# Stage A start-up reworked: the second chunk is fetched early into the idle `v` buffer, and the first trip is reordered on every engine

A Trainium2 kernel in raw Bass, reviewed for correctness before it was run.

## The reference

~~~python
import numpy as np
import jax
import jax.numpy as jnp
def _softmax(x, axis=-1):
    return jax.nn.softmax(x, axis=axis)
def _gelu(x):
    return jax.nn.gelu(x, approximate=True)
def _silu(x):
    return jax.nn.silu(x)
def _sigmoid(x):
    return jax.nn.sigmoid(x)
def _layernorm(x, axis=-1, eps=1e-05):
    m = jnp.mean(x, axis=axis, keepdims=True)
    v = jnp.var(x, axis=axis, keepdims=True)
    return (x - m) / jnp.sqrt(v + eps)
def _scatter_add(tgt, idx, src, axis=0):
    return tgt.at[idx].add(src)
def _segment_sum(src, seg, n):
    return jax.ops.segment_sum(src, seg, n)
kernel_name = 'mk_macaron_d1_jaxref_r4_12f82f'
def setup_inputs(seed: int=0):
    np.random.seed(seed)
    _w = jnp.asarray
    def _L0_attn_setup():
        import jax, jax.numpy as jnp
        import numpy as np
        import math
        B, T, E, H = (4, 512, 256, 16)
        D = E // H
        rng = jax.random.key(seed)
        k1, k2, k3, k4, k5 = jax.random.split(rng, 5)
        scale_w = 1.0 / math.sqrt(E)
        return {'query': jax.random.normal(k1, (B, T, E), jnp.float32), 'key': jax.random.normal(k2, (B, T, E), jnp.float32), 'value': jax.random.normal(k3, (B, T, E), jnp.float32), 'in_proj_weight': jax.random.normal(k4, (3 * E, E), jnp.float32) * scale_w, 'out_proj_weight': jax.random.normal(k5, (E, E), jnp.float32) * scale_w}
    _L0_attn_in = _L0_attn_setup()
    def _L0_ffn_setup():
        import jax, jax.numpy as jnp
        import numpy as np
        E = 8
        K = 2
        D = 256
        B, N = (4, 1024)
        DC = 128
        key = jax.random.key(seed)
        ks = jax.random.split(key, 6)
        x = jax.random.normal(ks[0], (B, N, D), jnp.float32)
        cond = jax.random.normal(ks[1], (B, N, DC), jnp.float32)
        mask = jnp.ones((B, N), jnp.float32)
        W_shared = jax.random.normal(ks[2], (D, D), jnp.float32) * 0.02
        W_expert = jax.random.normal(ks[3], (D, D), jnp.float32) * 0.02
        W_gate = jax.random.normal(ks[4], (D, E - 1), jnp.float32) * 0.02
        bias = jnp.zeros((D,), jnp.float32)
        return dict(x=x, cond=cond, mask=mask, W_shared=W_shared, W_expert=W_expert, W_gate=W_gate, bias=bias)
    _L0_ffn_in = _L0_ffn_setup()
    _d = {'L0_attn_query': _L0_attn_in['query'], 'L0_attn_key': _L0_attn_in['key'], 'L0_attn_value': _L0_attn_in['value'], 'L0_attn_in_proj_weight': _L0_attn_in['in_proj_weight'], 'L0_attn_out_proj_weight': _L0_attn_in['out_proj_weight'], 'L0_ffn_cond': _L0_ffn_in['cond'], 'L0_ffn_mask': _L0_ffn_in['mask'], 'L0_ffn_W_shared': _L0_ffn_in['W_shared'], 'L0_ffn_W_expert': _L0_ffn_in['W_expert'], 'L0_ffn_W_gate': _L0_ffn_in['W_gate'], 'L0_ffn_bias': _L0_ffn_in['bias']}
    _x0 = _d['L0_attn_query']
    _d['L0_attn_query'] = jax.random.normal(jax.random.fold_in(jax.random.key(seed), 1), (8, 1024, 256), dtype=_x0.dtype)
    del _x0
    return _d
def reference(L0_attn_query, L0_attn_key, L0_attn_value, L0_attn_in_proj_weight, L0_attn_out_proj_weight, L0_ffn_cond, L0_ffn_mask, L0_ffn_W_shared, L0_ffn_W_expert, L0_ffn_W_gate, L0_ffn_bias):
    def _L0_attn_ref(query, key, value, in_proj_weight, out_proj_weight):
        import jax, jax.numpy as jnp
        import numpy as np
        import math
        B, T, E, H = (4, 512, 256, 16)
        D = E // H
        b, t, e = query.shape
        qkv = jnp.einsum('bte,fe->btf', query, in_proj_weight).reshape(b, t, 3, H, D)
        q = jnp.transpose(qkv[:, :, 0], (0, 2, 1, 3))
        k = jnp.transpose(qkv[:, :, 1], (0, 2, 1, 3))
        v = jnp.transpose(qkv[:, :, 2], (0, 2, 1, 3))
        q = q / math.sqrt(D)
        scores = jnp.einsum('bhqd,bhkd->bhqk', q, k)
        pos = jnp.arange(t)
        causal = pos[:, None] >= pos[None, :]
        scores = jnp.where(causal[None, None], scores, jnp.float32(-jnp.inf))
        attn = jax.nn.softmax(scores, axis=-1)
        out = jnp.einsum('bhqk,bhkd->bhqd', attn, v)
        out = jnp.transpose(out, (0, 2, 1, 3)).reshape(b, t, e)
        out = jnp.einsum('bte,fe->btf', out, out_proj_weight)
        return out
    def _L0_ffn_ref(x, cond, mask, W_shared, W_expert, W_gate, bias):
        import jax, jax.numpy as jnp
        import numpy as np
        E = 8
        K = 2
        D = 256
        B, N = (4, 1024)
        DC = 128
        b, n, d = x.shape
        T = b * n
        xf = x.reshape(T, d)
        scores = jax.nn.softmax(xf @ W_gate, axis=-1)
        expert_weights, _ = jax.lax.top_k(scores, K)
        expert_weights = expert_weights / expert_weights.sum(-1, keepdims=True)
        expert_indices = (jnp.arange(T * K) % E).reshape(T, K)
        te = expert_indices.reshape(-1)
        w = expert_weights.reshape(-1)
        capacity = K * T // E
        order = jnp.argsort(te, stable=True)
        sorted_e = te[order]
        hist = jnp.bincount(te, length=E)
        starts = jnp.concatenate([jnp.zeros((1,), hist.dtype), jnp.cumsum(hist)[:-1]])
        pos = jnp.arange(T * K) - starts[sorted_e]
        valid = pos < capacity
        dest = jnp.where(valid, sorted_e * capacity + pos, E * capacity)
        tok = order // K
        gathered = jnp.zeros((E * capacity + 1, d), x.dtype).at[dest].set(xf[tok])
        gathered = gathered[:-1]
        y = gathered @ W_expert.T
        contrib = w[order][:, None] * y[jnp.minimum(dest, E * capacity - 1)]
        moe_out = jnp.zeros((T, d), x.dtype).at[tok].add(jnp.where(valid[:, None], contrib, 0.0))
        shared = xf @ W_shared.T
        out = (shared + moe_out + bias).reshape(b, n, d)
        return out
    x = L0_attn_query
    x = x + 0.5 * _L0_ffn_ref(_layernorm(x, axis=-1), L0_ffn_cond, L0_ffn_mask, L0_ffn_W_shared, L0_ffn_W_expert, L0_ffn_W_gate, L0_ffn_bias)
    x = x + _L0_attn_ref(_layernorm(x, axis=-1), L0_attn_key, L0_attn_value, L0_attn_in_proj_weight, L0_attn_out_proj_weight)
    x = x + 0.5 * _L0_ffn_ref(_layernorm(x, axis=-1), L0_ffn_cond, L0_ffn_mask, L0_ffn_W_shared, L0_ffn_W_expert, L0_ffn_W_gate, L0_ffn_bias)
    return x
_drawn_inputs = setup_inputs
def setup_inputs(seed=0):
    import zlib
    import numpy as np
    out = dict(_drawn_inputs(seed))
    spreads = {'L0_ffn_bias': (0.0, 0.1)}
    factors = {}
    for name, (base, spread) in spreads.items():
        noise = np.random.default_rng([zlib.crc32(name.encode()), seed]).standard_normal(out[name].shape)
        drawn = base * np.exp(spread * noise) if base else spread * noise
        out[name] = jnp.asarray(drawn.astype(out[name].dtype))
    for name, factor in factors.items():
        out[name] = (out[name] * factor).astype(out[name].dtype)
    return out
~~~

## The kernel before

This version passed the check below.

Parts that the change does not touch are left out, as marked.

~~~python
from contextlib import ExitStack
import concourse.bass as bass
from concourse import mybir
F32 = mybir.dt.float32
F32R = mybir.dt.float32r
BF16 = mybir.dt.bfloat16
ALU = mybir.AluOpType
ACT = mybir.ActivationFunctionType
AX = mybir.AxisListType
P = 128
B, T, E = 8, 1024, 256
H, D = 16, 16
NEXP = 7
EPS = 1e-5
CHUNK = 512
TPC = CHUNK // P
NCHUNK = B * T // CHUNK
KC = E // P
GH = 4
NG = B * H // GH
GPB = H // GH
KT = T // P
BANK = 512
YL = E + NEXP + 1
W_QK, W_V, W_SH, W_EX, W_OUT = 0, 2 * E, 3 * E, 4 * E, 4 * E + YL
WCOLS = W_OUT + E
W_FFN, W_QKV, W_PROJ = slice(W_SH, W_OUT), slice(W_QK, W_SH), slice(W_OUT, WCOLS)
HALF = P // 2
TERMS = ((0, 0), (0, 1), (1, 0))
SROWS = len(TERMS) * D
SROWS_M = SROWS + 2
PAIRS = GH // 2
S_ORDER = (1, 0, 2, 3)
NBUF = 3
AHEAD = 3
MASKED = -1.0e38
SLOTS = [
# ... lines 38 to 47 left out
NSLOT = len(SLOTS)
TILES = NSLOT * GH
DIAG = [[off for j, q0, n, off in s if q0 == j * P] for s in SLOTS]
DIAG_SLOTS = [s for s in range(NSLOT) if DIAG[s]]
LOW_DONE, HIGH_DONE = 2, 8
VALUE_PIECES = [[(s, *piece) for piece in SLOTS[s] if (s > LOW_DONE) == (piece[1] >= BANK)] for s in range(NSLOT)]
VALUE_PIECES[LOW_DONE + 1] += [(LOW_DONE, *piece) for piece in SLOTS[LOW_DONE] if piece[1] >= BANK]
PROB_BUF = [s % 3 for s in range(NSLOT)]
# ... lines 56 to 66 left out
UNITS = ([unit_of((5, h), (1, h)) for h in range(GH)] + [unit_of((4, h), (2, h)) for h in range(GH)] +
         [unit_of((6, h), (0, h)) for h in range(GH)] + [unit_of((3, s), (3, s + 2)) for s in range(2)] +
         [unit_of((7, h)) for h in range(GH)])
UNITS = UNITS[:12] + UNITS[14:] + UNITS[12:14]
NUNIT = len(UNITS)
assert NUNIT % 2 == 0 and all(t[1] % 2 == u % 2 for u in range(NUNIT) for t in UNITS[u][1])
EARLY = (B - 1) * H
UNITS_IN_A = 13
# ... lines 75 to 78 left out
SB, MB = 3, 4
UNITS_AHEAD = AHEAD * GH // 2
TURN_SLOT = NSLOT - AHEAD
TURN_TILE = TURN_SLOT * GH + GH - 1
class Arena:
    def __init__(self, nc, ctx, hold=None):
        self.nc, self.ctx, self.hold = nc, ctx, hold
    def sb(self, name, shape, dt=F32):
        return self.ctx.enter_context(self.nc.sbuf_tensor(name, shape, dt))
    def sem(self, name):
        return self.ctx.enter_context(self.nc.semaphore(name))
# ... lines 90 to 96 left out
class Hold:
    COLS = 8
# ... lines 99 to 126 left out
GATE_LINKS = 10
class Ffn:
    def __init__(self, ar, name, w, banks, zero, col=0):
# ... lines 130 to 147 left out
        self.xl_ready = sem("xl_ready")
    def dve_stats(self, dve, k, t, x):
        dve.bn_stats(self.stats[:, t, :], x[:, t, :]).then_inc(self.bn_done, 1)
    def dve_aggregate(self, dve, k, first=False):
        dve.wait_ge(self.bn_done, k * TPC + TPC)
        if not first:
            dve.wait_ge(self.xn_ready, k * TPC)
        self.hold.dve(dve, self.col)
        for t in range(TPC):
            dve.bn_aggr(self.mv[:, t, :], self.stats[:, t, :]).then_inc(self.mv_ready, 1)
    def pool_rstd(self, pool, k, mhalf, first=False):
        ch = Chain(pool, self.pool_chain, k * 4)
        pool.wait_ge(self.mv_ready, k * TPC + TPC)
        if not first:
            pool.wait_ge(self.xn_ready, k * TPC)
        pool.tensor_tensor(self.nmean[:], self.zero[:], self.mv[:, :, 0], ALU.subtract).then_inc(self.pool_chain, 1)
        ch.n += 1
        ch(pool.tensor_scalar(self.veps[:], self.mv[:, :, 1], EPS, None, ALU.add))
        ch(pool.tensor_tensor(self.rstd[:], self.veps[:], mhalf[:], ALU.pow))
        pool.tensor_tensor(self.nbias[:], self.nmean[:], self.rstd[:], ALU.mult).then_inc(self.pool_chain, 1)
    def act_normalise(self, act, k, x, first=False, tiles=range(TPC)):
        if tiles[0] == 0:
            act.wait_ge(self.pool_chain, k * 4 + 4)
            if not first:
                act.wait_ge(self.t_ready, k * KC)
        for t in tiles:
            act.activation(self.xn[:, t, :], x[:, t, :], ACT.Identity, scale=self.rstd[:, t:t + 1],
                           bias=self.nbias[:, t:t + 1]).then_inc(self.xn_ready, 1)
    def pe_transpose(self, pe, k, ident, src=None):
        src = self.xn if src is None else src
        for ch in range(KC):
            for t in range(TPC):
                if ch == 0:
                    pe.wait_ge(self.xn_ready, k * TPC + t + 1)
                last = pe.transpose(self.banks["T"][ch][:, t * P:(t + 1) * P],
                                    src[:, t, ch * P:(ch + 1) * P], ident[:])
            last.then_inc(self.t_ready, 1)
    def act_high(self, act, k):
        for ch in range(KC):
            act.wait_ge(self.t_ready, k * KC + ch + 1)
            act.copy(self.xh[:, ch, :], self.banks["T"][ch][:]).then_inc(self.xh_ready, 1)
    def dve_low(self, dve, k, chs=range(KC)):
        for ch in chs:
            dve.wait_ge(self.xh_ready, k * KC + ch + 1)
            dve.tensor_tensor(self.xl[:, ch, :], self.banks["T"][ch][:], self.xh[:, ch, :].bitcast(F32),
                              ALU.subtract).then_inc(self.xl_ready, 1)
    def tile(self, t):
        cols = slice(t * P, (t + 1) * P)
        return [self.xh[:, ch, cols] for ch in range(KC)], [self.xl[:, ch, cols] for ch in range(KC)]
    def whole(self):
        return [self.xh[:, ch, :] for ch in range(KC)], [self.xl[:, ch, :] for ch in range(KC)]
class Experts:
    def __init__(self, ar, name, w, banks, ln, turns=1):
# ... lines 201 to 215 left out
        self.acc_ready = sem("acc_ready")
        self.xb_ready = sem("xb_ready")
        self.gate_chain = sem("gate_chain")
        self.ex_ready = sem("ex_ready")
        self.out_ready = sem("out_ready")
    def pe_tile(self, pe, k, t):
        n = k * TPC + t
        sh, ex = self.banks["F"][t % 2]
        if t == 0:
            pe.wait_ge(self.ln.xl_ready, k * KC + KC)
        if not (k is FIRST and t < 2):
            pe.wait_ge(self.yl_ready, n - 1)
            pe.wait_ge(self.acc_ready, n - 1)
        lh, ll = self.ln.tile(t)
# ... lines 230 to 233 left out
        project(pe, sh[:, 0:E], lh, ll, [wh[:, ch, cols] for ch in range(KC)],
                [wl[:, ch, cols] for ch in range(KC)]).then_inc(self.ffn_ready, 1)
    def act_tile(self, act, k, t, first=False, turn=0):
        act.wait_ge(self.ffn_ready, k * TPC + t + 1)
        if not first:
            act.wait_ge(self.out_ready, k * TPC - self.turns * TPC + t + 1)
        act.mul(self.yl[turn][:, t, :], self.banks["F"][t % 2][1][:, 0:YL], 0.5).then_inc(self.yl_ready, 1)
    def dve_tile(self, dve, k, t, turn=0):
        dve.wait_ge(self.ffn_ready, k * TPC + t + 1)
        dve.wait_ge(self.xb_ready, k * TPC + t + 1)
        dve.scalar_tensor_tensor(out=self.acc[turn][:, t, :], in0=self.banks["F"][t % 2][0][:, 0:E], scalar=0.5,
                                 in1=self.xb[:, t, :], op0=ALU.mult, op1=ALU.add).then_inc(self.acc_ready, 1)
    def dve_logits(self, dve, k, turn=0):
        ch = Chain(dve, self.gate_chain, k * GATE_LINKS)
        dve.wait_ge(self.yl_ready, k * TPC + TPC)
        logits = self.yl[turn][:, :, E:E + NEXP]
        ch(dve.tensor_reduce(self.lmax[:], logits, AX.X, ALU.max))
        ch(dve.tensor_tensor(self.dl[:], logits, self.lmax[:].unsqueeze(2).to_broadcast([P, TPC, NEXP]), ALU.subtract))
    def dve_gate(self, dve, k):
        ch = Chain(dve, self.gate_chain, k * GATE_LINKS)
        ch.n = 2
# ... lines 255 to 266 left out
        assert ch.n == GATE_LINKS
    def act_exp(self, act, k):
        act.wait_ge(self.gate_chain, k * GATE_LINKS + 2)
        act.activation(self.ex[:, :, 0:NEXP], self.dl[:], ACT.Exp, scale=2.0).then_inc(self.ex_ready, 1)
    def dve_out(self, dve, k, t, out, turn=0):
        if t == 0:
            dve.wait_ge(self.acc_ready, k * TPC + TPC)
        dve.scalar_tensor_tensor(out=out[:, t, :], in0=self.yl[turn][:, t, 0:E], scalar=self.wsum[:, t:t + 1],
                                 in1=self.acc[turn][:, t, :], op0=ALU.mult, op1=ALU.add).then_inc(self.out_ready, 1)
    def pool_xb(self, pool, k, x, hbias, first=False):
        for t in range(TPC):
            if not first:
                pool.wait_ge(self.acc_ready, k * TPC - TPC + t + 1)
            pool.tensor_tensor(self.xb[:, t, :], x[:, t, :], hbias[:], ALU.add).then_inc(self.xb_ready, 1)
class _First(int):
    pass
FIRST = _First(0)
class Ahead:
    GROUPS = 2
    STACK = 16 * 2 * 2 * len(TERMS)
    def __init__(self, ar):
# ... lines 288 to 295 left out
        self.ready = ar.sem("mask_ready")
    def load(self, sp, scratch, i, qs, ks, sem):
        b, gg = i // GPB, i % GPB
        for n, parts in enumerate(TERMS):
# ... lines 300 to 321 left out
class First:
    LOADS = 16 * 2 * KC
    def __init__(self, ar):
        self.num = ar.sb("num", [P, KC, CHUNK])
        self.rden = ar.sb("rden", [P, KC, CHUNK])
        self.on = ar.sb("on", [P, KC, CHUNK])
        self.x1 = ar.sb("x1", [P, TPC, E])
        self.o_loaded = ar.sem("o_loaded")
        self.x1_loaded = ar.sem("x1_loaded")
        self.on_ready = ar.sem("on_ready")
    def load_num(self, sp, scratch, c, num=None, sem=None):
        for ch in range(KC):
            heads = bass.ds(c // 2 * H + ch * (H // KC), H // KC)
            sp.dma_start((self.num if num is None else num)[:, ch, :], scratch["o_rows"][heads, 0:D, bass.ds(c % 2, 1)].rearrange(
                "h d f n -> h d (f n)")).then_inc(self.o_loaded if sem is None else sem, 16)
    def load_rden(self, sp, scratch, c, rden=None, sem=None):
        for ch in range(KC):
            heads = bass.ds(c // 2 * H + ch * (H // KC), H // KC)
            sp.dma_start((self.rden if rden is None else rden)[:, ch, :], scratch["r"][heads, bass.ds(c % 2 * CHUNK, CHUNK)].unsqueeze(1).to_broadcast(
                [H // KC, D, CHUNK])).then_inc(self.o_loaded if sem is None else sem, 16)
    def load_x1(self, sp, scratch, c, x1=None, sem=None):
        sp.dma_start((self.x1 if x1 is None else x1)[:], scratch["x1"][bass.ds(c, 1)].rearrange("a p t e -> p (a t) e")).then_inc(self.x1_loaded if sem is None else sem, 16)
def stage_a(nc, psum, pairs_of_banks, const, io, scratch, ahead):
    ident, mhalf, zero, hbias, wh, wl, hold = const
    with ExitStack() as ctx:
        ar = Arena(nc, ctx, hold)
        banks = {"T": psum[0:2], "F": [psum[2:4], psum[4:6]], "Q": psum[6:8]}
        x = ar.sb("a_x", [P, TPC, E])
        x1 = ar.sb("a_x1", [P, TPC, E])
        qk = ar.sb("a_qk", [P, 2 * KC, 2, CHUNK], F32R)
        v = ar.sb("a_v", [P, TPC, E])
        stage = ar.sb("a_stage", [P, KC, WCOLS])
        brow = ar.sb("a_brow", [P, E])
        ln1 = Ffn(ar, "a_ln1", (wh, wl), banks, zero)
        ln2 = Ffn(ar, "a_ln2", (wh, wl), banks, zero, 1)
        ffn = Experts(ar, "a_ffn", (wh, wl), banks, ln1)
        wf_loaded = ar.sem("wf_loaded")
        wp_loaded = ar.sem("wp_loaded")
        brow_loaded = ar.sem("brow_loaded")
        pad_ready = ar.sem("pad_ready")
        wh_ready = ar.sem("wh_ready")
        wl_ready = ar.sem("wl_ready")
        b_ready = ar.sem("b_ready")
        c_ready = ar.sem("c_ready")
        x_loaded = ar.sem("x_loaded")
        x1_stored = ar.sem("x1_stored")
        qk_stored = ar.sem("qk_stored")
        v_stored = ar.sem("v_stored")
        qkv_ready = ar.sem("qkv_ready")
        qh_ready = ar.sem("qh_ready")
        ql_ready = ar.sem("ql_ready")
        NQK, QKV = 2 * KC, 2 * KC + TPC // 2
        PROJ = [("qk", 0), ("qk", 1), ("v", 0), ("v", 1), ("qk", 2), ("qk", 3)]
        PROJ_EARLY = 3
        proj_bank = [*banks["F"][0], *banks["F"][1], *banks["Q"]]
        last_bank = [*banks["F"][1], *banks["Q"], *banks["F"][1]]
        def bank_of(last, j):
            return (last_bank if last else proj_bank)[j]
        def unit_pair(u):
            return pairs_of_banks[u // 2 if u < 4 else u % 2]
        block = ctx.enter_context(nc.Block())
        @block.sync
        def _(sp):
            def load_weights(names, sem):
                for name in names:
                    src, col = io["weights"][name]
                    n = src.shape[1]
                    sp.dma_start(stage[:, :, col:col + n], src.rearrange("(k p) n -> p k n", p=P)).then_inc(sem, 16)
            def load(c):
                sp.dma_start(x[:], io["x"][bass.ds(c, 1)].rearrange("a p t e -> p (a t) e")).then_inc(x_loaded, 16)
            def store_x1(c):
                sp.wait_ge(ffn.out_ready, c * TPC + TPC)
                sp.dma_start(scratch["x1"][bass.ds(c, 1)].rearrange("a p t e -> p (a t) e"), x1[:]).then_inc(x1_stored, 16)
            def store_qkv(c):
                for j in range(NQK):
                    sp.wait_ge(ql_ready, c * NQK + j + 1)
                    dst = scratch["qk"][bass.ds(c // 2, 1), j // KC, :, (j % KC) * P:(j % KC + 1) * P, bass.ds(c % 2, 1)]
                    sp.dma_start(dst.rearrange("a q r f n -> r (a q) (f n)"), qk[:, j, :, :].bitcast(F32)).then_inc(qk_stored, 16)
                sp.wait_ge(qh_ready, c * QKV + QKV)
                sp.dma_start(scratch["v"][bass.ds(c, 1)].rearrange("a t p e -> p (a t) e"), v[:]).then_inc(v_stored, 16)
            def step(c, prev, nxt2):
                if nxt2:
                    sp.wait_ge(ln1.xn_ready, c * TPC + 2 * TPC)
                    sp.wait_ge(ffn.xb_ready, c * TPC + 2 * TPC)
                    load(c + 2)
                store_x1(c)
                if prev:
                    store_qkv(c - 1)
            load(0)
            load_weights(("shared", "expert", "gate"), wf_loaded)
            sp.dma_start(brow[:], io["bias"].rearrange("(a n) -> a n", a=1).to_broadcast([P, E])).then_inc(brow_loaded, 16)
            load_weights(("qkv", "out"), wp_loaded)
            sp.wait_ge(ln1.xn_ready, TPC)
            sp.wait_ge(ffn.xb_ready, TPC)
            load(1)
            step(0, False, True)
            with loop(sp, 1, NCHUNK - 1 - ahead.GROUPS) as c:
                step(c, True, True)
            sp.wait_ge(qk_stored, T // CHUNK * NQK * 16)
            for g in range(ahead.GROUPS):
                c = NCHUNK - 1 - ahead.GROUPS + g
                step(c, True, c < NCHUNK - 2)
                ahead.load(sp, scratch, g, ahead.qs[g], ahead.ks[g], ahead.stacked[g])
            step(NCHUNK - 1, True, False)
            store_qkv(NCHUNK - 1)
            sp.wait_ge(x1_stored, NCHUNK * 16)
            sp.wait_ge(qk_stored, NCHUNK * NQK * 16)
            sp.wait_ge(v_stored, NCHUNK * 16)
        @block.gpsimd
        def _(pool):
            pool.memset(ident[:], 0.0).then_inc(c_ready, 1)
            pool.memset(mhalf[:], -0.5).then_inc(c_ready, 1)
            pool.memset(zero[:], 0.0).then_inc(c_ready, 1)
            pool.memset(ffn.ex[:], 0.0).then_inc(c_ready, 1)
            pool.memset(stage[:, :, W_EX + E + NEXP:W_EX + YL], 0.0).then_inc(pad_ready, 1)
            pool.wait_ge(c_ready, 4)
            pool.affine_select(out=ident[:], in_=ident[:], compare_op=ALU.not_equal, fill=1.0, base=0,
                               pattern=[[-1, P]], channel_multiplier=1).then_inc(c_ready, 1)
            pool.wait_ge(x_loaded, 16)
            pool.wait_ge(b_ready, 1)
            ln1.pool_rstd(pool, 0, mhalf, first=True)
            ffn.pool_xb(pool, 0, x, hbias, first=True)
            def step(c, nxt):
                if nxt:
                    ln1.pool_rstd(pool, c + 1, mhalf)
                    ffn.pool_xb(pool, c + 1, x, hbias)
                ln2.pool_rstd(pool, c, mhalf, first=(c is FIRST))
            step(FIRST, True)
            pool.wait_ge(ln2.pool_chain, 4)
            ahead.pool_mask(pool)
            with loop(pool, 1, NCHUNK - 1) as c:
                step(c, True)
            step(NCHUNK - 1, False)
        @block.scalar
        def _(act):
            act.preload_act_table(ACT.Exp)
            def high_weights(cols):
                act.copy(wh[:, :, cols], stage[:, :, cols]).then_inc(wh_ready, 1)
            act.wait_ge(wf_loaded, 3 * 16)
            act.wait_ge(pad_ready, 1)
            high_weights(W_FFN)
            act.wait_ge(x_loaded, 16)
            ln1.act_normalise(act, 0, x, first=True)
            ln1.act_high(act, 0)
            def high(c, j, first, last=False):
                kind, i = PROJ[j]
                act.wait_ge(qkv_ready, c * QKV + j + 1)
                if kind == "v":
                    if not first:
                        act.wait_ge(v_stored, c * 16)
                    act.copy(v[:, 2 * i:2 * i + 2, :], bank_of(last, j)[:].rearrange("p (t e) -> p t e", t=2)).then_inc(qh_ready, 1)
                else:
                    if not first:
                        act.wait_ge(qk_stored, c * NQK * 16)
                    act.mul(qk[:, i, 0, :], bank_of(last, j)[:], 0.25 if i < KC else 1.0).then_inc(qh_ready, 1)
            def step(c, prev, nxt, prev_first=False):
                first = c is FIRST
                def norm2(*tiles):
                    if prev:
                        ln2.act_normalise(act, FIRST if prev_first else c - 1, x1, prev_first, tiles)
                def norm1(*tiles):
                    if nxt:
                        ln1.act_normalise(act, c + 1, x, False, tiles)
                norm2(0)
                ffn.act_tile(act, c, 0, first)
                norm2(1, 2)
                ffn.act_tile(act, c, 1, first)
                norm2(3)
                ffn.act_tile(act, c, 2, first)
                if prev:
                    ln2.act_high(act, c - 1)
                norm1(0)
                ffn.act_tile(act, c, 3, first)
                norm1(1)
                ffn.act_exp(act, c)
                norm1(2, 3)
                if first:
                    act.wait_ge(wp_loaded, 2 * 16)
                    high_weights(W_QKV)
                    high_weights(W_PROJ)
                if prev:
                    for j in range(PROJ_EARLY):
                        high(c - 1, j, prev_first)
                if nxt:
                    ln1.act_high(act, c + 1)
                if prev:
                    for j in range(PROJ_EARLY, QKV):
                        high(c - 1, j, prev_first)
            step(FIRST, False, True)
            step(1, True, True, True)
            with loop(act, 2, NCHUNK - 1) as c:
                step(c, True, True)
            step(NCHUNK - 1, True, False)
            ln2.act_normalise(act, NCHUNK - 1, x1)
            ln2.act_high(act, NCHUNK - 1)
            for j in range(QKV):
                high(NCHUNK - 1, j, False, last=True)
        @block.vector
        def _(dve):
            def low_weights(cols, n):
                dve.wait_ge(wh_ready, n)
                dve.tensor_tensor(wl[:, :, cols], stage[:, :, cols], wh[:, :, cols].bitcast(F32), ALU.subtract).then_inc(wl_ready, 1)
            def low(c, i, last=False):
                j = PROJ.index(("qk", i))
                dve.wait_ge(qh_ready, c * QKV + j + 1)
                dve.scalar_tensor_tensor(out=qk[:, i, 1, :], in0=bank_of(last, j)[:], scalar=0.25 if i < KC else 1.0,
                                         in1=qk[:, i, 0, :].bitcast(F32), op0=ALU.mult,
                                         op1=ALU.subtract).then_inc(ql_ready, 1)
            def maximum(u):
                dve.wait_ge(ahead.m_tile, 2 * u + 2)
                if u >= 2:
                    dve.wait_ge(ahead.m_read, u - 1)
                hold.dve(dve, 4 + u % 4)
                ahead.dve_unit(dve, 0, u, unit_pair(u))
            def step(c, prev, nxt):
                ffn.dve_tile(dve, c, 0)
                if nxt:
                    dve.wait_ge(x_loaded, c * 16 + 32)
                    for t in (0, 1):
                        ln1.dve_stats(dve, c + 1, t, x)
                ffn.dve_tile(dve, c, 1)
                if nxt:
                    for t in (2, 3):
                        ln1.dve_stats(dve, c + 1, t, x)
                    ln1.dve_aggregate(dve, c + 1)
                ffn.dve_tile(dve, c, 2)
                if prev:
                    ln2.dve_low(dve, c - 1)
                ffn.dve_tile(dve, c, 3)
                ffn.dve_logits(dve, c)
                ffn.dve_gate(dve, c)
                if not nxt:
                    maximum(0)
                if prev:
                    low(c - 1, 0)
                    dve.wait_ge(x1_stored, c * 16)
                    dve.wait_ge(ln2.xn_ready, c * TPC)
                for t in range(TPC):
                    ffn.dve_out(dve, c, t, x1)
                    if t:
                        dve.wait_ge(ffn.out_ready, c * TPC + t)
                        ln2.dve_stats(dve, c, t - 1, x1)
                dve.wait_ge(ffn.out_ready, c * TPC + TPC)
                ln2.dve_stats(dve, c, TPC - 1, x1)
                ln2.dve_aggregate(dve, c, first=(c is FIRST))
                if prev:
                    low(c - 1, 1)
                if nxt:
                    ln1.dve_low(dve, c + 1)
                else:
                    maximum(1)
                if prev:
                    low(c - 1, 2)
                    low(c - 1, 3)
            dve.wait_ge(x_loaded, 16)
            for t in range(TPC):
                ln1.dve_stats(dve, 0, t, x)
            ln1.dve_aggregate(dve, 0, first=True)
            low_weights(W_FFN, 1)
            dve.wait_ge(brow_loaded, 16)
            dve.tensor_scalar(hbias[:], brow[:], 0.5, None, ALU.mult).then_inc(b_ready, 1)
            ln1.dve_low(dve, 0)
            step(FIRST, False, True)
            low_weights(W_QKV, 2)
            low_weights(W_PROJ, 3)
            with loop(dve, 1, NCHUNK - 1) as c:
                step(c, True, True)
            dve.wait_ge(ahead.ready, 2)
            step(NCHUNK - 1, True, False)
            maximum(2)
            ln2.dve_low(dve, NCHUNK - 1)
            maximum(3)
            for i, units in enumerate(((4,), (5, 6, 7), (8,), range(9, UNITS_IN_A))):
                low(NCHUNK - 1, i, last=True)
                for u in units:
                    maximum(u)
        @block.tensor
        def _(pe):
            def qkv(c, js, first=False, last=False):
                th, tl = ln2.whole()
                for j in js:
                    kind, i = PROJ[j]
                    if j == 0:
                        pe.wait_ge(ln2.xl_ready, c * KC + KC)
                        if first:
                            pe.wait_ge(wl_ready, 3)
# ... lines 608 to 620 left out
                    else:
                        cols = slice(W_V, W_V + E)
                        for t in (2 * i, 2 * i + 1):
                            lh, ll = ln2.tile(t)
# ... lines 625 to 627 left out
            def max_unit(u):
                if u == 0:
                    pe.wait_ge(ahead.stacked[0], ahead.STACK)
                    pe.wait_ge(ln2.xl_ready, (NCHUNK - 1) * KC)
                elif u == 2:
                    pe.wait_ge(ql_ready, (NCHUNK - 2) * NQK + 2)
                elif u < 4:
                    pe.wait_ge(ahead.m_read, u)
                else:
                    pe.wait_ge(ahead.m_read, u - 1)
                for half in range(2):
                    ahead.pe_unit_tile(pe, ahead.qs[0], ahead.ks[0], u, half, unit_pair(u)[:, half * BANK:(half + 1) * BANK])
            def step(c, prev, nxt, prev_first=False):
                if prev and not prev_first:
                    pe.wait_ge(ql_ready, c * NQK - 2 * NQK + 2)
                ffn.pe_tile(pe, c, 0)
                if prev and not prev_first:
                    pe.wait_ge(qh_ready, c * QKV - 2 * QKV + 4)
                ffn.pe_tile(pe, c, 1)
                ffn.pe_tile(pe, c, 2)
                if prev:
                    ln2.pe_transpose(pe, c - 1, ident)
                ffn.pe_tile(pe, c, 3)
                if not nxt:
                    max_unit(0)
                    qkv(c - 1, range(4))
                    max_unit(1)
                    qkv(c - 1, range(4, QKV))
                    return
                if prev:
                    qkv(c - 1, range(PROJ_EARLY), prev_first)
                ln1.pe_transpose(pe, c + 1, ident)
                if prev:
                    qkv(c - 1, range(PROJ_EARLY, QKV), prev_first)
            pe.wait_ge(c_ready, 5)
            ln1.pe_transpose(pe, 0, ident)
            pe.wait_ge(wl_ready, 1)
            step(FIRST, False, True)
            step(1, True, True, True)
            pairs(pe, 2, NCHUNK - 1, lambda c: step(c, True, True))
            step(NCHUNK - 1, True, False)
            max_unit(2)
            pe.wait_ge(ahead.m_read, 2)
            ln2.pe_transpose(pe, NCHUNK - 1, ident)
            max_unit(3)
            for j in range(QKV):
# ... lines 674 to 677 left out
def stage_b(nc, psum, pairs_of_banks, const, scratch, ahead, chunk):
    ident, _, zero, *_, hold = const
    with ExitStack() as ctx:
        ar = Arena(nc, ctx, hold)
# ... lines 682 to 713 left out
        ND = len(DIAG_SLOTS)
        class Group:
# ... lines 716 to 719 left out
            def at(self, per, more=0):
                return self.r * (NBUF * per) + (self.k * per + more)
            def turn(self, per, more=0):
                return self.r * per + (self.k // NBUF * per + more)
            def next(self, n):
                return Group(self.r, self.k + n) if not isinstance(self.r, int) else Group(0, self.k + n)
            @property
            def first(self):
                return isinstance(self.r, int) and self.k == 0
        def ring(g, t):
            return g.k * (TILES + 1) + t + (t >= TURN_TILE)
        def score_bank(g, t, last):
            if last:
                n = t % (SB + MB)
                return m_bank[n - SB] if n >= SB else s_bank[ring(g, n) % SB]
            return s_bank[ring(g, t) % SB]
        def turn_bank(g):
            return s_bank[(ring(g, TURN_TILE) - 1) % SB]
        def groups(eng, step):
            step(Group(0, 0), False)
# ... lines 740 to 746 left out
        def _(sp):
            def load(g):
                ahead.load(sp, scratch, g.at(1) % NG, qs[g.buf], ks[g.buf], stacked[g.buf])
            def load_v(g):
                i = g.at(1)
# ... lines 752 to 773 left out
            def step(g, last):
                if not last:
                    if not g.first:
                        sp.wait_ge(s_tile, g.at(TILES))
                    load(g.next(2))
                    sp.wait_ge(vx_ready, g.at(1, 1))
                    load_v(g.next(1))
# ... lines 781 to 788 left out
                if last:
                    sp.wait_ge(r_ready, 1)
                    sp.dma_start(scratch["r"][0:EARLY, :], den[:]).then_inc(r_stored, 16)
                else:
                    place_m(g.next(1))
                store(g, 0)
# ... lines 795 to 825 left out
        def _(act):
            def out_m(g):
                act.wait_ge(m_turned, g.at(1, 1))
                if not g.first:
                    p = g.next(-1)
                    act.wait_ge(m_placed[p.buf], p.turn(32, 32))
                bank = turn_bank(g.next(-1)) if g.k or not isinstance(g.r, int) else s_bank[SB - 1]
                act.copy(mt[:], bank[0:2 * GH * KT, 0:P]).then_inc(m_out, 1)
            def out_o(g, half):
# ... lines 835 to 904 left out
        def _(pe):
            def turn_m(g):
# ... lines 907 to 913 left out
                pe.transpose(bank[:, 0:P],
                             mparts[:].rearrange("p q r n -> p (q r n)").bitcast(F32), ident[:]).then_inc(m_turned, 1)
            def max_tile(g, t):
                u = t // 2
# ... lines 918 to 993 left out
class Tail:
    SPLIT = 2
# ... lines 996 to 1019 left out
    def pe_tile(self, pe, k, t, first):
# ... lines 1021 to 1028 left out
        lh, ll = self.ln.tile(t)
# ... lines 1030 to 1040 left out
        if t % 2 == 1:
            last.then_inc(self.sh_done, 1)
    def act_tile(self, act, k, t, turn, fresh):
        act.wait_ge(self.ex_done, k * TPC + t + 1)
        if not fresh:
# ... lines 1046 to 1050 left out
    def act_scale(self, act, k, turn):
        act.wait_ge(self.gate_chain, k * GATE_LINKS + GATE_LINKS)
        for t in range(self.SPLIT, TPC):
            act.activation(self.yl[turn][:, t, 0:E], self.yl[turn][:, t, 0:E], ACT.Identity, scale=self.wsum[:, t:t + 1],
                           bias=self.ln.zero[:, 0:1]).then_inc(self.scaled, 1)
    def act_exp(self, act, k):
        act.wait_ge(self.gate_chain, k * GATE_LINKS + 2)
        act.activation(self.ex[:, :, 0:NEXP], self.dl[:], ACT.Exp, scale=2.0).then_inc(self.ex_ready, 1)
    def dve_collect(self, dve, k, p, x, turn, fresh):
# ... lines 1060 to 1063 left out
        dve.scalar_tensor_tensor(out=self.acc[turn][:, two, :].rearrange("p t e -> p (t e)"), in0=self.banks["S"][p][:], scalar=0.5,
                                 in1=x[:, two, :].rearrange("p t e -> p (t e)"), op0=ALU.mult,
                                 op1=ALU.add).then_inc(self.acc_ready, 1)
    def dve_logits(self, dve, k, turn):
        ch = Chain(dve, self.gate_chain, k * GATE_LINKS)
        dve.wait_ge(self.yl_ready, k * TPC + TPC)
        logits = self.yl[turn][:, :, E:E + NEXP]
        ch(dve.tensor_reduce(self.lmax[:], logits, AX.X, ALU.max))
        ch(dve.tensor_tensor(self.dl[:], logits, self.lmax[:].unsqueeze(2).to_broadcast([P, TPC, NEXP]), ALU.subtract))
    def dve_gate(self, dve, k, prev_scaled):
        ch = Chain(dve, self.gate_chain, k * GATE_LINKS)
        ch.n = 2
# ... lines 1076 to 1093 left out
    def dve_outs(self, dve, k, turn, fresh, tiles):
        self.out_free(dve, k, turn, fresh)
        dve.wait_ge(self.acc_ready, k * 2 + (1 if tiles[-1] < 2 else 2))
        for t in tiles:
            dve.scalar_tensor_tensor(out=self.out[turn][:, t, :], in0=self.yl[turn][:, t, 0:E], scalar=self.wsum[:, t:t + 1],
                                     in1=self.acc[turn][:, t, :], op0=ALU.mult, op1=ALU.add).then_inc(self.dve_out_done, 1)
    def pool_outs(self, pool, k, turn, fresh):
        self.out_free(pool, k, turn, fresh)
        pool.wait_ge(self.acc_ready, k * 2 + 2)
        for t in range(self.SPLIT, TPC):
            pool.wait_ge(self.scaled, k * 2 + t - 1)
            pool.tensor_tensor(self.out[turn][:, t, :], self.yl[turn][:, t, 0:E], self.acc[turn][:, t, :],
                               ALU.add).then_inc(self.pool_out_done, 1)
    def store(self, sp, io, k, turn, last=False):
        if last:
            sp.wait_ge(self.dve_out_done, k * 2 + TPC)
        else:
            sp.wait_ge(self.dve_out_done, k * 2 + 2)
            sp.wait_ge(self.pool_out_done, k * 2 + 2)
        sp.dma_start(io["out"][bass.ds(k, 1)].rearrange("a p t e -> p (a t) e"), self.out[turn][:]).then_inc(self.stored[turn], 16)
def stage_c(nc, psum, const, io, scratch, chunk):
    ident, mhalf, zero, hbias, wh, wl, hold = const
    with ExitStack() as ctx:
# ... lines 1117 to 1125 left out
        LOADS = chunk.LOADS
# ... lines 1127 to 1146 left out
        LAST = NCHUNK - 1
# ... lines 1148 to 1182 left out
        def _(pool):
            pool.memset(ffn.ex[:], 0.0).then_inc(c_ready, 1)
            def divide(c, turn):
                pool.wait_ge(o_loaded[turn], c * (LOADS // 2) + (LOADS // 2 if turn else 0))
                if not (isinstance(c, int) and c == 1):
                    pool.wait_ge(ol_ready, c * KC)
# ... lines 1189 to 1252 left out
        def _(dve):
            def residual(c, p, parity, later, later2):
                if p == 0:
# ... lines 1256 to 1259 left out
                    if later2:
                        dve.wait_ge(ln.xn_ready, c * TPC - TPC)
                dve.wait_ge(op_ready, c * TPC + 2 * p + 2)
                two = slice(2 * p, 2 * p + 2)
                dve.tensor_tensor(x2[parity][:, two, :].rearrange("p t e -> p (t e)"), o_bank[p][:],
                                  x1[parity][:, two, :].rearrange("p t e -> p (t e)"), ALU.add).then_inc(x2_ready, 1)
            def stats(c, p, parity):
                dve.wait_ge(x2_ready, c * 2 + p + 1)
# ... lines 1268 to 1338 left out
def macaron(nc, x, wqkv_t, wsh_t, wex_t, wgate, wout_t, bias, out):
    scr_qk = nc.dram_tensor("scr_qk", [B, 2, 2, E, T // CHUNK, CHUNK], F32).ap()
    scr_v = nc.dram_tensor("scr_v", [NCHUNK, TPC, P, E], F32).ap()
    scr_x1 = nc.dram_tensor("scr_x1", [NCHUNK, P, TPC, E], F32).ap()
    scr_o = nc.dram_tensor("scr_o", [NG, P, 2, CHUNK], F32).ap()
    scr_r = nc.dram_tensor("scr_r", [B * H, T], F32).ap()
# ... lines 1345 to 1361 left out
    with ExitStack() as ctx:
        ar = Arena(nc, ctx)
        pairs_of_banks = [ctx.enter_context(nc.psum_tensor(f"banks{n}", [P, 2 * BANK], F32)) for n in range(4)]
# ... lines 1365 to 1378 left out
def kernel(**inputs):
# ... lines 1380 to 1394 left out
    args = [nc.dram_tensor(n, a.shape, mybir.dt.from_np(a.dtype), kind="ExternalInput").ap() for n, a in arrays.items()]
    out = nc.dram_tensor("out", [B * T, E], F32, kind="ExternalOutput").ap()
# ... lines 1397 to 1400 left out
~~~

## The change

The first trip of stage A used to wait until `x` had been consumed before chunk 1 could be fetched. This version loads chunk 1 into `v`, which is idle until the first value projection, so its statistics, normalisation, transposes and residual input overlap chunk 0's FFN. Chunk 2 then goes into `x` as soon as chunk 0 releases it, one chunk earlier than before. The first trip is written out separately on ScalarE and VectorE and takes a short path on TensorE; later trips keep their form with adjusted load counts.

~~~diff
--- before.py
+++ after.py
@@ -363,8 +363,9 @@
         wl_ready = ar.sem("wl_ready")
         b_ready = ar.sem("b_ready")
         c_ready = ar.sem("c_ready")
         x_loaded = ar.sem("x_loaded")
+        second_loaded = ar.sem("second_loaded")
         x1_stored = ar.sem("x1_stored")
         qk_stored = ar.sem("qk_stored")
         v_stored = ar.sem("v_stored")
         qkv_ready = ar.sem("qkv_ready")
@@ -408,14 +409,15 @@
                 if prev:
                     store_qkv(c - 1)
             load(0)
             load_weights(("shared", "expert", "gate"), wf_loaded)
+            sp.dma_start(v[:], io["x"][1:2].rearrange("a p t e -> p (a t) e")).then_inc(second_loaded, 16)
             sp.dma_start(brow[:], io["bias"].rearrange("(a n) -> a n", a=1).to_broadcast([P, E])).then_inc(brow_loaded, 16)
             load_weights(("qkv", "out"), wp_loaded)
             sp.wait_ge(ln1.xn_ready, TPC)
             sp.wait_ge(ffn.xb_ready, TPC)
-            load(1)
-            step(0, False, True)
+            load(2)
+            step(0, False, False)
             with loop(sp, 1, NCHUNK - 1 - ahead.GROUPS) as c:
                 step(c, True, True)
             sp.wait_ge(qk_stored, T // CHUNK * NQK * 16)
             for g in range(ahead.GROUPS):
@@ -437,15 +439,15 @@
             pool.wait_ge(c_ready, 4)
             pool.affine_select(out=ident[:], in_=ident[:], compare_op=ALU.not_equal, fill=1.0, base=0,
                                pattern=[[-1, P]], channel_multiplier=1).then_inc(c_ready, 1)
             pool.wait_ge(x_loaded, 16)
+            ln1.pool_rstd(pool, 0, mhalf, first=True)
             pool.wait_ge(b_ready, 1)
-            ln1.pool_rstd(pool, 0, mhalf, first=True)
             ffn.pool_xb(pool, 0, x, hbias, first=True)
             def step(c, nxt):
                 if nxt:
                     ln1.pool_rstd(pool, c + 1, mhalf)
-                    ffn.pool_xb(pool, c + 1, x, hbias)
+                    ffn.pool_xb(pool, c + 1, v if c is FIRST else x, hbias)
                 ln2.pool_rstd(pool, c, mhalf, first=(c is FIRST))
             step(FIRST, True)
             pool.wait_ge(ln2.pool_chain, 4)
             ahead.pool_mask(pool)
@@ -462,13 +464,17 @@
             high_weights(W_FFN)
             act.wait_ge(x_loaded, 16)
             ln1.act_normalise(act, 0, x, first=True)
             ln1.act_high(act, 0)
+            act.wait_ge(second_loaded, 16)
             def high(c, j, first, last=False):
                 kind, i = PROJ[j]
                 act.wait_ge(qkv_ready, c * QKV + j + 1)
                 if kind == "v":
-                    if not first:
+                    if first:
+                        act.wait_ge(ln1.xn_ready, 2 * TPC)
+                        act.wait_ge(ffn.xb_ready, 2 * TPC)
+                    else:
                         act.wait_ge(v_stored, c * 16)
                     act.copy(v[:, 2 * i:2 * i + 2, :], bank_of(last, j)[:].rearrange("p (t e) -> p t e", t=2)).then_inc(qh_ready, 1)
                 else:
                     if not first:
@@ -481,8 +487,19 @@
                         ln2.act_normalise(act, FIRST if prev_first else c - 1, x1, prev_first, tiles)
                 def norm1(*tiles):
                     if nxt:
                         ln1.act_normalise(act, c + 1, x, False, tiles)
+                if first:
+                    ffn.act_tile(act, c, 0, first)
+                    ln1.act_normalise(act, 1, v)
+                    for t in range(1, TPC):
+                        ffn.act_tile(act, c, t, first)
+                    ln1.act_high(act, 1)
+                    ffn.act_exp(act, c)
+                    act.wait_ge(wp_loaded, 2 * 16)
+                    high_weights(W_QKV)
+                    high_weights(W_PROJ)
+                    return
                 norm2(0)
                 ffn.act_tile(act, c, 0, first)
                 norm2(1, 2)
                 ffn.act_tile(act, c, 1, first)
@@ -494,12 +511,8 @@
                 ffn.act_tile(act, c, 3, first)
                 norm1(1)
                 ffn.act_exp(act, c)
                 norm1(2, 3)
-                if first:
-                    act.wait_ge(wp_loaded, 2 * 16)
-                    high_weights(W_QKV)
-                    high_weights(W_PROJ)
                 if prev:
                     for j in range(PROJ_EARLY):
                         high(c - 1, j, prev_first)
                 if nxt:
@@ -535,9 +548,9 @@
                 ahead.dve_unit(dve, 0, u, unit_pair(u))
             def step(c, prev, nxt):
                 ffn.dve_tile(dve, c, 0)
                 if nxt:
-                    dve.wait_ge(x_loaded, c * 16 + 32)
+                    dve.wait_ge(x_loaded, c * 16 + 16)
                     for t in (0, 1):
                         ln1.dve_stats(dve, c + 1, t, x)
                 ffn.dve_tile(dve, c, 1)
                 if nxt:
@@ -562,9 +575,9 @@
                         dve.wait_ge(ffn.out_ready, c * TPC + t)
                         ln2.dve_stats(dve, c, t - 1, x1)
                 dve.wait_ge(ffn.out_ready, c * TPC + TPC)
                 ln2.dve_stats(dve, c, TPC - 1, x1)
-                ln2.dve_aggregate(dve, c, first=(c is FIRST))
+                ln2.dve_aggregate(dve, c)
                 if prev:
                     low(c - 1, 1)
                 if nxt:
                     ln1.dve_low(dve, c + 1)
@@ -579,10 +592,26 @@
             ln1.dve_aggregate(dve, 0, first=True)
             low_weights(W_FFN, 1)
             dve.wait_ge(brow_loaded, 16)
             dve.tensor_scalar(hbias[:], brow[:], 0.5, None, ALU.mult).then_inc(b_ready, 1)
+            dve.wait_ge(second_loaded, 16)
+            for t in range(TPC):
+                ln1.dve_stats(dve, 1, t, v)
             ln1.dve_low(dve, 0)
-            step(FIRST, False, True)
+            ln1.dve_aggregate(dve, 1)
+            for t in range(TPC):
+                ffn.dve_tile(dve, FIRST, t)
+            ffn.dve_logits(dve, FIRST)
+            ln1.dve_low(dve, 1)
+            ffn.dve_gate(dve, FIRST)
+            for t in range(TPC):
+                ffn.dve_out(dve, FIRST, t, x1)
+                if t:
+                    dve.wait_ge(ffn.out_ready, t)
+                    ln2.dve_stats(dve, FIRST, t - 1, x1)
+            dve.wait_ge(ffn.out_ready, TPC)
+            ln2.dve_stats(dve, FIRST, TPC - 1, x1)
+            ln2.dve_aggregate(dve, FIRST, first=True)
             low_weights(W_QKV, 2)
             low_weights(W_PROJ, 3)
             with loop(dve, 1, NCHUNK - 1) as c:
                 step(c, True, True)
@@ -646,9 +675,13 @@
                 ffn.pe_tile(pe, c, 1)
                 ffn.pe_tile(pe, c, 2)
                 if prev:
                     ln2.pe_transpose(pe, c - 1, ident)
+                if c is FIRST:
+                    ln1.pe_transpose(pe, 1, ident)
                 ffn.pe_tile(pe, c, 3)
+                if c is FIRST:
+                    return
                 if not nxt:
                     max_unit(0)
                     qkv(c - 1, range(4))
                     max_unit(1)
~~~

## The check

The check is the build for the chip, then a run in the instruction-level simulator with its race detector on. The run must end, and the outputs must be finite and agree with the reference within bounds. The ways it can end:

A. it passes
B. a data race: two accesses to the same memory (SBUF, PSUM or DRAM) that nothing orders, a PSUM bank conflict among them
C. a semaphore race: a wait that different increments can meet, or an increment or clear that is not ordered with a wait and can change what the wait sees
D. deadlock or hang: instructions wait on each other for ever, whether the build finds the cycle, the simulator stops, or the run times out
E. NaN or inf turns up in an output or on the way
F. wrong values: finite, but they differ from the reference by more than the check allows
G. a read of memory that was never written or still holds another tile's data, or an access out of bounds
H. the build refuses the kernel: no space, an operand or instruction that the hardware rules do not allow, or a check of the builder such as low-precision accumulation
I. the chip stops the program with an error

## The review, before the run

**`x` and `x_loaded`.** Chunk 1 no longer increments `x_loaded`. Load 0 gives 16, load 2 gives 32, and load c gives 16c for c ≥ 2. Trip c needs chunk c+1, which is 16c+16, and the code waits `dve.wait_ge(x_loaded, c * 16 + 16)`. Trip 1 needs 32 and trip 14 needs 240. The loads are chunk 0, chunk 2, chunks 3 to 14 from the SP loop (c = 1..12), and chunk 15 at c = 13. That is 15 loads, or 240.

`load(2)` overwrites `x` after `xn_ready >= 4` and `xb_ready >= 4`. These cover the ScalarE and GpSimd reads of chunk 0, and the statistics through `mv_ready`. Load 0 has landed by then, so no two `x_loaded` transfers overlap. SP trip 1 waits for 12 on both semaphores before load 3, so chunk 2 has been consumed.

**`v`.** The DMA writes it under `second_loaded`, a semaphore with one increment source. VectorE and ScalarE wait on it directly. GpSimd reads `v` in `pool_xb(1)` after `pool_rstd(1)` has waited `mv_ready >= 8`, which VectorE raises after its own wait. The first value copies overwrite `v` only after `act.wait_ge(ln1.xn_ready, 2 * TPC)` and `act.wait_ge(ffn.xb_ready, 2 * TPC)`. VectorE's statistics reads precede `xn_ready` 8 through `mv_ready` and `pool_chain`. Safe.

**T banks.** TensorE transposes chunk 1 between tiles 2 and 3 of chunk 0. `pe_tile(0,0)` already waited `xl_ready >= 2`, so both readers of chunk 0 have finished. The next writer is `ln2.pe_transpose(0)` in trip 1, behind `xl_ready >= 4`.

**`xn`, `xh`, `xl`.** `act_normalise(1)` waits `t_ready >= 2`. `act_high(1)` follows `act_tile(0,3)`, which waits `ffn_ready >= 4`, so TensorE has stopped reading chunk 0's `xh`. `dve_low(1)` follows `dve_tile(0,3)`, with the same bound for `xl`.

**`mv`, `rstd`, `nbias`.** `dve_aggregate(1)` and `pool_rstd(1)` both wait `xn_ready >= 4`. Safe.

**F banks.** `pe_tile(0,2)` and `pe_tile(0,3)` keep their `yl_ready`/`acc_ready` waits. In trip 1, tile 0 waits for 3 of each, so tile 2 of chunk 0 has been drained.

**Deadlock.**
- ScalarE does tile 0, then normalises chunk 1. That needs `pool_rstd(1)`, which needs `dve_aggregate(1)`, which needs chunk 0's `xn` and `xh`, chunk 1's statistics, and the loads and the weight copy waited for ahead of it on VectorE.
- TensorE waits for chunk 1's `xn` before tile 3. ScalarE's normalisation needs only tile 0, already issued.
- `pool_xb(1)` waits for `acc_ready` up to 4, but comes after `pool_rstd(1)`.
- `act_high(1)` precedes `act_exp(0)`, while `dve_low(1)` sits between logits and gate. `act_high(1)` needs nothing from VectorE's gate, so there is no cycle.
- Moving `b_ready` after `pool_rstd(0)` only relaxes the order. `pool_xb(0)` still follows it.

**Least trusted place: `ln1.stats`.** `ln1.dve_stats(dve, 1, t, v)` rewrites the statistics that `bn_aggr` of chunk 0 reads. The waits between them are `wh_ready`, `brow_loaded` and `second_loaded`, and none depends on that `bn_aggr`. Previously `dve_tile(0,0)` stood between and gave a semaphore chain through `ffn_ready`.

What remains is VectorE program order: an earlier read, then other VectorE instructions, then a later write. VectorE is a strict FIFO, and the Trainium skill's VectorE page reports stale data for a same-engine read after write, not for this direction. Values should be right. A detector that demands a semaphore for a same-engine write after read would report it. The new RAW pair, `bn_stats(1)` to `bn_aggr(1)`, is guarded by `bn_done >= 8`.

**Shapes, space, numerics.** `v` and `x` are both F32 `[P, TPC, E]`, and `io["x"][1:2]` has the layout of `bass.ds(1, 1)`. The cost is one more semaphore and no SBUF. The arithmetic is unchanged. `ln2.dve_aggregate(dve, c)` without `first` is right because `step` now starts at trip 1. `pad_ready`, `wp_loaded` and `wl_ready` counts are unchanged.

Chances: A 66%, B 23%, C 2%, D 4%, E 1%, F 2%, G 1%, H 1%, I 0%.

Forecast: A

## The result

The version failed with a data race.

~~~text
RaceCondition: Single-core race (core 0)
WRITE(a_ln1_stats) without proper synchronization with prior op READ(a_ln1_stats) which is DVE instruction #6, but this WRITE is only synchronized with DVE instructions through #4.
Prior Instruction I-811 : DVE BNStatsAggregate out=[dt.float32@a_ln1_mv_set:[[8, 128], [1, 2]]] in=[dt.float32@a_ln1_stats_set:[[24, 128], [1, 6]]]  update:S[a_ln1_mv_ready]++1
Current Instruction I-820 : DVE BNStats wait:S[second_loaded]>=16 out=[dt.float32@a_ln1_stats_set:[[24, 128], [1, 6]]] in=[dt.float32@a_v_set:[[1024, 128], [1, 256]]]  update:S[a_ln1_bn_done]++1
~~~

## The repair

A later version passed the same check. Against the failing version:

~~~diff
--- before.py
+++ after.py
@@ -588,18 +588,19 @@
                     low(c - 1, 3)
             dve.wait_ge(x_loaded, 16)
             for t in range(TPC):
                 ln1.dve_stats(dve, 0, t, x)
             ln1.dve_aggregate(dve, 0, first=True)
             low_weights(W_FFN, 1)
             dve.wait_ge(brow_loaded, 16)
             dve.tensor_scalar(hbias[:], brow[:], 0.5, None, ALU.mult).then_inc(b_ready, 1)
             dve.wait_ge(second_loaded, 16)
+            dve.wait_ge(ln1.mv_ready, TPC)
             for t in range(TPC):
                 ln1.dve_stats(dve, 1, t, v)
             ln1.dve_low(dve, 0)
             ln1.dve_aggregate(dve, 1)
             for t in range(TPC):
                 ffn.dve_tile(dve, FIRST, t)
             ffn.dve_logits(dve, FIRST)
             ln1.dve_low(dve, 1)
             ffn.dve_gate(dve, FIRST)
~~~

## Why

The race is on `ln1.stats`, VectorE against VectorE. Both halves of it run before the first trip.

The prior read is in `ln1.dve_aggregate(dve, 0, first=True)`, where `dve.bn_aggr(self.mv[:, t, :], self.stats[:, t, :])` reads chunk 0's statistics. The later write is the new loop `ln1.dve_stats(dve, 1, t, v)`, which puts chunk 1's statistics into the same `stats` tile.

**The numbers in the message.** The VectorE block opens with four `bn_stats`, which are instructions 1 to 4 if counted from one and if no VectorE instruction comes before the block. `dve_aggregate` then waits `bn_done` for `k * TPC + TPC`, which is 4. That wait orders VectorE behind its own instructions through #4, the figure that the tool prints.

The read is #6. If `hold.dve` issues one instruction (#5), #6 is the aggregate of t = 0. Its lines are left out, so this is inferred. The names fit: counting three more aggregates and then three waits and two VectorE instructions as one number each, I-811 leads to I-820. The write carries `wait:S[second_loaded]>=16`, so it is the first `bn_stats` after that wait, t = 0 of chunk 1.

**Why no wait between them helps.** Three waits lie between the aggregates and the new writes:
- `wh_ready >= 1` is raised by ScalarE in `high_weights(W_FFN)`. Before it, ScalarE waits only on `wf_loaded` and `pad_ready`.
- `brow_loaded >= 16` is raised by a DMA.
- `second_loaded >= 16` is raised by a DMA.

None of them depends on `mv_ready`, so none proves that any `bn_aggr` has finished. VectorE's known progress stays at #4.

**What ordered the pair before.** In the old code `ln1.dve_low(dve, 0)` came before every `dve_stats` of chunk 1. It waits for `xh_ready`. `xh_ready` follows `t_ready`, then `xn_ready`, then `pool_chain`, and `pool_rstd` starts with `pool.wait_ge(self.mv_ready, k * TPC + TPC)`. That chain proves all four aggregates complete. `dve_tile(0, 0)` repeated the proof. The change moved the chunk 1 statistics above `ln1.dve_low(dve, 0)`, and the ordering that had come with that call was lost.

**The repair.** It adds one line, `dve.wait_ge(ln1.mv_ready, TPC)`, directly before the loop. Each aggregate adds 1 to `mv_ready`, and at that point only chunk 0's four can have done so. The value 4 therefore means that all four reads are done. It cannot hang, because those aggregates stand earlier in the same queue and wait only for the finished `bn_stats`, for whatever `hold.dve` waits for, and for nothing after them. It creates a real ordering and does not mask the report. The repaired version passes, so with this line in place the check found no other fault. Moving the statistics below `ln1.dve_low(dve, 0)` should also restore the order, with less overlap; that is not run.

The evidence does not settle whether the values were ever wrong, since the run stopped at the race.

## On a chip

Harm on a chip looks unlikely but is not settled. The Trainium skill's PSUM page calls VectorE's queue strict FIFO, and its VectorE page describes a pipeline drain after each op, though it adds that a next op that is not held starts earlier. The stale data measured there is for a same-engine read after write, while this is a write after a read, with five other VectorE instructions between each aggregate and the rewrite of its statistics. Nothing shown measures that direction.

## The review in hindsight

The review found the exact place and the exact reason. It named `ln1.stats`, listed `wh_ready`, `brow_loaded` and `second_loaded`, and said that none depends on the aggregate. It then forecast A, with 23% on B.

The step that went wrong is from "Values should be right." to the forecast A. That sentence answers whether the data survives, and nothing in the run refutes it. The check also asks whether the two accesses are ordered, and the message shows that VectorE's program order did not count as such an order here. The review even wrote that a detector demanding one "would report it", and without support held it less likely that this detector is one.

The code gave only a hint. The kernel waits on its own engine's semaphores, as in `dve.wait_ge(self.bn_done, k * TPC + TPC)`, though that wait guards a read after a write. In the passing version this very pair was covered by a semaphore chain, so that pass gave no evidence that program order alone is accepted here.

The review was right that `dve_tile(0,0)` used to stand between and gave a semaphore chain. It was not the only cover: `ln1.dve_low(dve, 0)` stood before it, and its `xh_ready` wait leads back to `mv_ready`. The old wait for chunk 1 on `x_loaded` did so too, because `load(1)` followed a wait for `xn_ready`.

## What to carry to other kernels

When work is hoisted earlier on one engine, list the waits that it now precedes and trace what each had proved about that engine's own earlier instructions, because a wait for another engine's result often orders same-engine buffer reuse too. In this run the race detector did not take program order on VectorE as ordering a write after a read, so for a single-buffered tile check that some wait between the last read and the rewrite can be met only after that read has completed; here three waits stood between and none had that property. If the reader already increments a semaphore, check which count proves that all the reads are done and whether the writer waits for it.
